# A change to a kernel

A Trainium2 kernel in raw Bass. Each change is traced through the code before it is run; then its result is given, and at the end why.

## The inputs

The reference program's inputs, by name, type and shape:

~~~text
L0_attn_x: float32 [4, 1024, 256]
L0_attn_W_DQ: float32 [256, 64]
L0_attn_W_UQ: float32 [64, 256]
L0_attn_W_QR: float32 [64, 128]
L0_attn_W_DKV: float32 [256, 64]
L0_attn_W_UK: float32 [64, 256]
L0_attn_W_UV: float32 [64, 256]
L0_attn_W_KR: float32 [256, 8]
L0_attn_W_O: float32 [256, 256]
L0_ffn_Wg: float32 [256, 8]
L0_ffn_W1: float32 [8, 256, 512]
L0_ffn_b1: float32 [8, 512]
L0_ffn_W2: float32 [8, 512, 256]
L0_ffn_b2: float32 [8, 256]
~~~

## The kernel

This version passes the check below. Parts that the changes do not touch are left out, as marked.

~~~python
from contextlib import ExitStack
import concourse.bass as bass
import numpy as np
from concourse import mybir
ALU = mybir.AluOpType
ACT = mybir.ActivationFunctionType
AX = mybir.AxisListType
F32 = mybir.dt.float32
F32R = mybir.dt.float32r
I32 = mybir.dt.int32
U32 = mybir.dt.uint32
P = 128
B, S, D = 4, 1024, 256
HEADS, DH, DR, LAT = 16, 16, 8, 64
QUAD = 32
GROUPS = HEADS // 4
TILES = S // P
CHUNK = 512
CHUNKS = S // CHUNK
DT = D // P
FIRST_CONSTS = 3
CONSTS = 11
DVE_MAIN_STEPS, DVE_LATE_STEPS = 8, 48
WEIGHT_LOADS = 2 * 8 + 2
STACK_DMAS = 8
E, TOPK, HID = 8, 2, 512
FT = HID // P
EPS = 1e-5
SCALE = float(DH + DR) ** -0.5
CLIP = 80.0
EXP_LO = float(np.exp(-CLIP * SCALE))
EXP_HI = float(np.exp(CLIP * SCALE))
TOKENS = B * S
REGION = TOKENS + P
SPARE = E * REGION
MOE_TILES = (TOKENS * TOPK + E * (P - 1)) // P + 1
assert MOE_TILES % 2 == 0
ROW = D + 2
DUMMY = 2 * P
UNITS = [(g, c, kt, hp) for g in range(GROUPS) for c in range(CHUNKS)
         for kt in range(4 * c + 4) for hp in range(2)]
NU = len(UNITS)
PER_G = NU // GROUPS
C0 = 8
LAG = 6
S_SLOTS, P_SLOTS = 3, LAG + 2
POOL_BEHIND = 1
def offset_in_chunk(c, kt):
    return max(0, kt - 4 * c) * P
def is_diag(u):
    _, c, kt, _ = UNITS[u]
    return kt >= 4 * c
def behind(b, u, k, before):
    if u >= k:
        return b, u - k
    return (b - 1, NU + u - k) if before else None
MASKS_BEFORE = [sum(is_diag(v) for v in range(u)) for u in range(NU + 1)]
N_MASK = MASKS_BEFORE[NU]
MISC = {}
def place(kind, group, positions, first=0):
    for n, i in enumerate(positions):
        assert group * PER_G + i not in MISC
        MISC[group * PER_G + i] = (kind, n + first)
PLAN = dict(proj=[1, 3, 8, 9], ot=[6, 16], at=[10, 12, 17, 20], wo=[11, 14, 19, 22], x1t=[10, 12, 14, 17], lg=[11, 13, 15, 18], x_t=[19, 20, 21, 22], rk=[11], c_t=[14, 18], kr=[19, 20, 21, 22], v=[10, 11, 12, 13])
RSTD_AT, NORM_AT, ROUTE_AT, EXP_AT, GATES_AT, POS_AT, SCATTER_AT = 24, 24, 43, 47, 51, 59, 62
# ... lines 66 to 71 left out
ACT_TAKES = ("x_t", "c_t", "v", "at", "x1t")
LATE = ("at", "wo", "x1t", "lg", "rk")
NEXT = ("x_t", "c_t", "kr", "v")
JOBS = {"proj": 16, "ot": 8, "at": 4, "wo": 4, "x1t": 4, "lg": 4, "rk": 1, "x_t": 4, "c_t": 2,
        "kr": 4, "v": 4}
PROLOGUE = ([("x_t", 0), ("x_t", 1), ("c_t", 0), ("kr", 0), ("proj", 0), ("kr", 1), ("x_t", 2), ("x_t", 3),
             ("proj", 1), ("c_t", 1), ("kr", 2), ("proj", 2), ("kr", 3), ("proj", 3)]
            + [("v", n) for n in range(4)])
EPILOGUE = [("at", 0), ("at", 1), ("wo", 0), ("wo", 1), ("ot", 7), ("at", 2), ("at", 3), ("wo", 2), ("wo", 3),
            ("x1t", 0), ("x1t", 1), ("lg", 0), ("lg", 1), ("rk", 0),
            ("x1t", 2), ("x1t", 3), ("lg", 2), ("lg", 3), ("rk", 1)]
def tiles_of(h):
    return range(TILES) if h is None else range(h * TILES // 2, (h + 1) * TILES // 2)
def span(h):
    tiles = tiles_of(h)
    return slice(tiles[0], tiles[-1] + 1)
def part(b, h, per_batch=1):
    if h is None:
        return (b + 1) * per_batch
    return b * per_batch + (h + 1) * max(per_batch // 2, 1)
class Tally:
    def __init__(self):
        self.n, self.reg, self.start, self.per, self.at = 0, None, 0, 0, 0
    def value(self):
        return self.n if self.reg is None else (self.reg - self.start) * self.per + self.n
    def next(self):
        self.n += 1
        return self.value()
    def enter(self, reg, start, per):
        self.reg, self.start, self.per, self.at = reg, start, per, self.n
    def leave(self, iterations):
        assert self.n - self.at == self.per, f"{self.n - self.at} steps in the loop"
        self.n, self.reg = self.at + iterations * self.per, None
def layer(nc, x, w_dq, w_uq, w_qr, w_dkv, w_uk, w_uv, w_kr, w_o, wg, w1, b1, w2, b2,
          c_ident, c_sel, c_rope, c_tri, c_iota, out, dbg=None):
    ctx = ExitStack()
    with ctx:
        def sem(name):
            return ctx.enter_context(nc.semaphore(name))
        psum_scope = ExitStack()
        def psum(name, shape, where=None):
            return (where or psum_scope).enter_context(nc.psum_tensor(name, shape, F32))
        x1_d = dbg[0] if dbg else nc.dram_tensor("x1_scratch", (TOKENS, D), F32).ap()
        xs_d = dbg[1] if dbg else nc.dram_tensor("expert_in_scratch", (SPARE + P, ROW), F32).ap()
        ys_d = nc.dram_tensor("expert_out_scratch", (DUMMY + TOPK * TOKENS, D), F32).ap()
        keep = ctx
        def sb(name, shape, dt=F32, where=None):
            return (where or keep).enter_context(nc.sbuf_tensor(name, shape, dt))
# ... lines 120 to 170 left out
        A = attn_scope
# ... lines 172 to 195 left out
        def piece(at, *shape):
            view = scratch[:, at:at + int(np.prod(shape))]
            return view if len(shape) == 1 else view.rearrange("p (a b) -> p a b", a=shape[0])
        NT = MOE_TILES
        EXPERT, READ = range(2)
# ... lines 201 to 228 left out
        def bank_for(kind, n, sequence):
            if sequence is None:
                return misc[:]
            i = sequence.index((kind, n)) % (2 * S_SLOTS)
            return scores[:, i // 2, i % 2, :]
        x_tiles = x.rearrange("b (n t p) d -> (b n) p t d", t=2, p=P)
        x_batch = x.rearrange("b (t p) d -> b p t d", p=P)
        x1_batch = x1_d.rearrange("(b t p) d -> b p t d", b=B, p=P)
        with nc.Block() as block:
            @block.sync
            def _(sp):
                n = 0
                def const(dst, src):
                    nonlocal n
                    n += 1
                    sp.dma_start(dst, src).then_inc(s_first if n <= FIRST_CONSTS else s_const, 16)
# ... lines 245 to 265 left out
                def x_in_load(b, m):
                    sp.wait_ge(ready["x_t"], b * 4 + m - 1)
                    sp.nop(nofuse=True)
                    sp.dma_start(x_in[:, m % 2], x_tiles[b * 4 + m]).then_inc(s_xin[m % 2], 16)
                def stack(b, g):
                    sp.wait_ge(s_lo, (b * GROUPS + g + 1) * 4)
                    sp.nop(nofuse=True)
                    if not (isinstance(b, int) and b * GROUPS + g < 2):
                        sp.wait_ge(s_qk, (b * GROUPS + g - 1) * PER_G)
                    for j in range(4):
                        for r in range(4):
                            q_part, k_part = r // 2, 2 + r % 2
                            sp.dma_start(stacks[QUAD * r:QUAD * (r + 1), g % 2, j].bitcast(F32),
                                         home[QUAD * j:QUAD * (j + 1), q_part:k_part + 1:k_part - q_part, :].bitcast(F32)
                                         ).then_inc(s_stack[j // 2], 16)
                def body(b, late, nxt):
                    if late:
                        if not (isinstance(b, int) and b < 2):
                            sp.wait_ge(s_x1st, 16 * (b - 1))
                            sp.nop(nofuse=True)
                            sp.wait_ge(s_scat, 256 * (b - 1))
                        sp.nop(nofuse=True)
                        sp.dma_start(z[:, :, 0:D], x_batch[b - 1]).then_inc(s_z, 16)
                    stack(b, 1)
# ... lines 290 to 292 left out
                    if late:
                        sp.wait_ge(s_x1, 8 * b)
                        sp.nop(nofuse=True)
                        sp.dma_start(x1_batch[b - 1], z[:, :, 0:D]).then_inc(s_x1st, 16)
                    stack(b, 2)
                    if nxt:
# ... lines 299 to 326 left out
                sp.wait_ge(s_x1, 8 * B)
                sp.dma_start(x1_batch[B - 1], z[:, :, 0:D]).then_inc(s_x1st, 16)
                sp.wait_ge(tails_ready, 1)
                for e in range(E):
                    row = sp.value_load(tail_row[0:1, e:e + 1], min_val=0, max_val=SPARE - P)
                    sp.dma_start(xs_d[bass.ds(row, P), :], zero_rows[:]).then_inc(tails_zero, 16)
                sp.wait_ge(tails_zero, 16 * E)
                sp.wait_ge(s_spare, 16)
# ... lines 335 to 338 left out
            def _(pe):
                last = {}
                def job(kind, n, b, sequence=None):
# ... lines 342 to 372 left out
                    elif kind == "proj":
                        g, c, is_k = n // 4, (n % 4) // 2, n % 2
                        pe.wait_ge(taken["c_t"], b * 2 + c + 1)
                        rows = slice(LAT, P) if is_k else slice(0, LAT)
                        mm = nc.tensor.matmul(misc, wup[rows, g].rearrange("p j d -> p (j d)"),
                                              c_t[rows, c * CHUNK:(c + 1) * CHUNK], start=True, stop=True)
                    elif kind == "ot":
                        pe.wait_ge(s_acc, b * 8 + n + 1)
# ... lines 381 to 497 left out
            @block.scalar
            def _(act):
                def exp(b, u):
                    _, c, kt, _ = UNITS[u]
                    o = offset_in_chunk(c, kt)
                    act.wait_ge(s_qk, b * NU + u + 1)
                    if not (isinstance(b, int) and b == 0 and u < P_SLOTS):
                        act.wait_ge(s_pv, b * (NU // 2) + (u - P_SLOTS) // 2 + 1)
                    nc.scalar.activation(p_sb[:, u % P_SLOTS, :, o:CHUNK], scores[:, u % S_SLOTS, :, o:CHUNK],
                                         ACT.Exp, scale=SCALE).then_inc(s_exp, 1)
                def evac(kind, n, b, sequence=None):
                    act.wait_ge(ready[kind], b * JOBS[kind] + n + 1)
                    misc = bank_for(kind, n, sequence)
                    m2 = misc.rearrange("p (a n) -> p a n", a=2)
                    if kind == "x_t":
                        if not (isinstance(b, int) and b == 0):
                            act.wait_ge(ready["kr"], b * 4)
                        to = x_t[:, :, n * 2 * P:(n + 1) * 2 * P]
                    elif kind == "c_t":
                        if not (isinstance(b, int) and b == 0):
                            act.wait_ge(ready["proj"], b * 16)
                            act.wait_ge(ready["v"], b * 4)
                        to, m2 = c_t[:, n * CHUNK:(n + 1) * CHUNK], misc
                    elif kind == "v":
                        if not (isinstance(b, int) and b == 0):
                            act.wait_ge(s_vcopy, b)
                            act.wait_ge(s_pv, (b - 1) * (NU // 2) + (GROUPS - 1) * PER_G // 2)
                        last_g = (GROUPS - 1) * 4
                        vh = m2.rearrange("p t (h d) -> p t h d", d=DH)
                        nc.scalar.copy(v_aug[:, 2 * n:2 * n + 2, 0:last_g, 0:DH], vh[:, :, 0:last_g, :])
                        to, m2 = v_new[:, 2 * n:2 * n + 2, :], m2[:, :, last_g * DH:]
                    elif kind == "at":
                        if n >= 2:
                            act.wait_ge(ready["wo"], b * 4 + n - 1)
                        else:
                            act.wait_ge(ready["ot"], b * 8 + 7)
                        to = attn_t[:, n % 2, :, :]
                    elif kind == "x1t":
                        if n >= 2:
                            act.wait_ge(ready["lg"], b * 4 + n - 1)
                        to = x1_t[:, n % 2, :, :]
                    nc.scalar.copy(to, m2).then_inc(taken[kind], 1)
                def acc_out(b, n):
                    units = PER_G * (n // 2) + (C0 if n % 2 == 0 else PER_G)
                    act.wait_ge(s_pv, (b * NU + units) // 2 if isinstance(b, int) else b * (NU // 2) + units // 2)
                    if not (isinstance(b, int) and b == 0 and n < 2):
                        act.wait_ge(ready["ot"], b * 8 + n - 1)
                    nc.scalar.copy(o_t[:, n % 2, :], acc[:]).then_inc(s_acc, 1)
                def router_exp(b, h=None):
                    act.wait_ge(s_dexp, part(b, h))
                    nc.scalar.activation(ex[:, span(h)].rearrange("p t e -> p (t e)"),
                                         dlt[:, span(h)].rearrange("p t e -> p (t e)"), ACT.Exp).then_inc(s_eexp, 1)
# ... lines 550 to 570 left out
                body(0, False, True)
                with act.Fori(1, B - 1) as b:
                    body(b, True, True)
                body(B - 1, True, False)
# ... lines 575 to 582 left out
            def _(dve):
                main, late_t = Tally(), Tally()
                def evac(kind, n, b, sequence=None):
# ... lines 586 to 610 left out
                    elif kind == "ot":
# ... lines 612 to 615 left out
                        nc.vector.reciprocal(recip[:], m4[:, :, :, DH]).then_inc(c_main, 1)
                        dve.wait_ge(c_main, main.next())
                        nc.vector.tensor_tensor(
                            attn[:, 4 * c:4 * c + 4, g * 4 * DH:(g + 1) * 4 * DH].rearrange("p i (j d) -> p i j d", j=4),
                            m4[:, :, :, 0:DH], recip[:].unsqueeze(3).to_broadcast([P, 4, 4, DH]), ALU.mult
                        ).then_inc(taken[kind], 1)
                    elif kind == "wo":
# ... lines 623 to 626 left out
                        for t in range(2 * n, 2 * n + 2):
                            nc.vector.bn_stats(stats[:, t, :], z[:, t, 0:D]).then_inc(c_late, 1)
                            v = late_t.next()
                        dve.wait_ge(c_late, v)
                        dve.nop(nofuse=True)
                        for t in range(2 * n, 2 * n + 2):
                            nc.vector.bn_aggr(mv[:, t, :], stats[:, t, :]).then_inc(s_stat, 1)
# ... lines 634 to 642 left out
                def step(ins):
                    ins.then_inc(c_late, 1)
                    dve.wait_ge(c_late, late_t.next())
                def top_two(b, h=None):
                    ts, tiles = span(h), tiles_of(h)
                    sh = [P, len(tiles), E]
                    dve.wait_ge(taken["lg"], part(b, h, 4))
                    if not (isinstance(b, int) and b == 0):
                        dve.wait_ge(s_eexp, b)
                        dve.wait_ge(ready["rk"], b)
                    dve.nop(nofuse=True)
                    for t in tiles:
                        nc.vector.max(top[:, t, :], lg[:, t, :]).then_inc(c_late, 1)
                        v = late_t.next()
                    dve.wait_ge(c_late, v)
                    dve.nop(nofuse=True)
                    for t in tiles:
                        nc.vector.max_index(topi[:, t, :], top[:, t, :], lg[:, t, :]).then_inc(c_late, 1)
                        v = late_t.next()
                    nc.vector.tensor_tensor(dlt[:, ts], top[:, ts], top[:, ts, 0:1].to_broadcast(sh),
                                            ALU.subtract).then_inc(s_dexp, 1)
                    dve.wait_ge(c_late, v)
                    step(nc.vector.tensor_copy(topf[:, ts, 0:TOPK], topi[:, ts, 0:TOPK]))
                    for k in range(TOPK):
                        nc.vector.tensor_tensor(hot[:, k, ts], iota[:, 0:E].unsqueeze(1).to_broadcast(sh),
                                                topf[:, ts, k:k + 1].to_broadcast(sh),
                                                ALU.is_equal).then_inc(c_late, 1)
                        v = late_t.next()
                    dve.wait_ge(c_late, v)
                    nc.vector.tensor_tensor(hots[:, ts], hot[:, 0, ts], hot[:, 1, ts], ALU.add).then_inc(s_hot, 1)
                def gates_of(b, h=None):
                    ts = span(h)
                    dve.wait_ge(s_eexp, part(b, h))
                    step(nc.vector.tensor_reduce(den[:, ts].rearrange("p t o -> p (t o)"), ex[:, ts], AX.X, ALU.add))
                    step(nc.vector.reciprocal(den[:, ts], den[:, ts]))
                    step(nc.vector.tensor_tensor(gate_all[:, b, :, ts].rearrange("p k t -> p t k"), ex[:, ts, 0:TOPK],
                                                 den[:, ts].to_broadcast([P, len(tiles_of(h)), TOPK]), ALU.mult))
                def positions(b, h=None):
# ... lines 681 to 691 left out
                    if not (isinstance(b, int) and b == 0):
                        dve.wait_ge(s_scat, b * 256)
                    dve.nop(nofuse=True)
                    step(nc.vector.tensor_copy(z[:, ts, D:D + 1], token[:, ts]))
                    step(nc.vector.tensor_copy(z[:, ts, D + 1:D + 2], topf[:, ts, 0:1]))
# ... lines 697 to 699 left out
                def norm(b, t, h=None):
                    if t == tiles_of(h)[0]:
                        dve.wait_ge(s_rstd, part(b, h))
                    nc.vector.tensor_scalar(z[:, t, 0:D], z[:, t, 0:D], mv[:, t, 0:1], rstd[:, t, :],
                                            ALU.subtract, ALU.mult).then_inc(s_x1, 1)
                def clip(b, u):
                    _, c, kt, _ = UNITS[u]
                    o = offset_in_chunk(c, kt)
                    dve.wait_ge(s_exp, b * NU + u + 1)
                    pp = p_sb[:, u % P_SLOTS, :, o:CHUNK]
                    nc.vector.tensor_scalar(pp, pp, EXP_LO, EXP_HI, ALU.max, ALU.min).then_inc(s_clip, 1)
                def v_place(b):
                    if not (isinstance(b, int) and b == 0):
                        dve.wait_ge(s_pv, b * (NU // 2))
                    dve.wait_ge(taken["v"], (b + 1) * 4)
                    nc.vector.tensor_copy(v_aug[:, :, (GROUPS - 1) * 4:, 0:DH],
                                          v_new[:].rearrange("p t (h d) -> p t h d", d=DH)).then_inc(s_vcopy, 1)
# ... lines 717 to 749 left out
                def tables():
                    counts = load[:, 0, :]
                    steps = Tally()
                    def step(ins):
                        ins.then_inc(c_tab, 1)
                        dve.wait_ge(c_tab, steps.next())
                    step(nc.vector.tensor_scalar(row_shift, iota[:, 0:E], float(REGION), None, ALU.mult))
                    nc.vector.tensor_tensor(tail_row[:], counts, row_shift, ALU.add).then_inc(tails_ready, 1)
# ... lines 758 to 792 left out
                nc.vector.tensor_scalar(region0[:], iota[:, 0:E], float(REGION), None, ALU.mult).then_inc(c_main, 1)
                dve.wait_ge(c_main, main.next())
                nc.vector.tensor_scalar(token[:].rearrange("p t o -> p (t o)"), iota[:, 0:TILES], float(P),
                                        float(DUMMY + TOKENS - S), ALU.mult, ALU.add).then_inc(c_main, 1)
                dve.wait_ge(c_main, main.next())
                nc.vector.tensor_scalar(token[:].rearrange("p t o -> p (t o)"),
                                        token[:].rearrange("p t o -> p (t o)"), lane, None, ALU.add).then_inc(c_main, 1)
                dve.wait_ge(c_main, main.next())
                nc.vector.memset(acc[:], 0.0).then_inc(s_setup, 1)
                for kind, n in PROLOGUE:
# ... lines 803 to 830 left out
                tables()
            @block.gpsimd
            def _(pool):
                chain = Tally()
                def low_part(b, n):
                    c, is_k = (n % 4) // 2, n % 2
                    cs = slice(c * CHUNK, (c + 1) * CHUNK)
                    pool.wait_ge(s_hi, b * 16 + n + 1)
                    nc.gpsimd.tensor_tensor(home[:, 2 * is_k + 1, cs], full[:, is_k, :],
                                            home[:, 2 * is_k, cs].bitcast(F32), ALU.subtract).then_inc(s_lo, 1)
                def mask(b, u):
                    _, c, kt, _ = UNITS[u]
                    o = offset_in_chunk(c, kt)
                    pool.wait_ge(s_clip, b * NU + u + 1)
                    pool.nop(nofuse=True)
                    pp = p_sb[:, u % P_SLOTS, :, o:o + P]
                    nc.gpsimd.affine_select(out=pp, in_=pp, compare_op=ALU.is_ge, fill=0.0, base=0,
                                            pattern=[[0, 2], [1, P]], channel_multiplier=-1).then_inc(s_mask, 1)
                def rstd_of(b, h=None):
                    ts = span(h)
                    pool.wait_ge(s_stat, part(b, h, TILES))
                    pool.nop(nofuse=True)
                    nc.gpsimd.tensor_scalar(rstd[:, ts], mv[:, ts, 1:2], EPS, None, ALU.add).then_inc(c_pool, 1)
                    pool.wait_ge(c_pool, chain.next())
                    nc.gpsimd.tensor_tensor(rstd[:, ts], rstd[:, ts], expo[:, ts], ALU.pow).then_inc(s_rstd, 1)
                def scatter(b, n, h=None):
                    k, t = n % 2, n // 2
                    if t == tiles_of(h)[0] and k == 0:
                        pool.wait_ge(s_posr, part(b, h))
                        pool.wait_ge(s_x1, part(b, h, TILES))
                        pool.nop(nofuse=True)
                    nc.gpsimd.indirect_dma_start(
                        out=xs_d, out_offset=bass.IndirectOffsetOnAxis(ap=pos[:, k, t:t + 1], axis=0),
                        in_=z[:, t, :], in_offset=None).then_inc(s_scat, 16)
                def body(b, late, nxt):
                    for u in range(NU):
# ... lines 867 to 870 left out
                            elif nxt:
                                low_part(b + 1, n)
                        if late and u == RSTD_AT:
                            rstd_of(b - 1)
                        if late and SCATTER_AT <= u < SCATTER_AT + 2 * TILES:
                            scatter(b - 1, u - SCATTER_AT)
                        at = behind(b, u, POOL_BEHIND, late)
                        if at and is_diag(at[1]):
                            mask(*at)
                nc.gpsimd.memset(wup[:], 0.0).then_inc(s_zero, 1)
                nc.gpsimd.memset(wkr[:], 0.0).then_inc(s_zero, 1)
                nc.gpsimd.memset(v_aug[:], 1.0).then_inc(s_pool0, 1)
                nc.gpsimd.memset(expo[:], -0.5).then_inc(s_pool0, 1)
                nc.gpsimd.memset(load[:], 0.0).then_inc(s_pool0, 1)
                for n in range(4):
                    low_part(0, n)
                body(0, False, True)
                with pool.Fori(1, B - 1) as b:
                    chain.enter(b, 1, 1)
                    body(b, True, True)
                chain.leave(B - 2)
                body(B - 1, True, False)
                for u in range(NU - POOL_BEHIND, NU):
                    mask(B - 1, u)
                for h in range(2):
                    rstd_of(B - 1, h)
                for h in range(2):
                    for n in range(h * TILES, (h + 1) * TILES):
                        scatter(B - 1, n, h)
        psum_scope.close()
        attn_scope.close()
        s_xs = [sem(f"rows_loaded{i}") for i in range(2)]
        s_xsT_ps, s_xsT = sem("rows_t_in_psum"), sem("rows_t_ready")
        s_h_ps, s_h = sem("hidden_in_psum"), sem("hidden_ready")
        s_hT_ps, s_hT = sem("hidden_t_in_psum"), sem("hidden_t_ready")
        s_y_ps, s_y = sem("expert_out_in_psum"), sem("expert_out_ready")
        s_yst = [sem(f"expert_out_stored{i}") for i in range(2)]
        s_dest = sem("destinations_ready")
        c_dest = sem("destination_chain")
        s_res = [sem(f"residual_loaded{i}") for i in range(2)]
        rows = sb("rows", [P, 2, TOPK, TILES, D])
        res = sb("res", [P, 2, TILES, D])
        moe_scope = ExitStack()
        M = moe_scope
        xs = sb("xs", [P, 2, ROW], where=M)
        mine = sb("mine", [P, 2, 1], where=M)
        destf = sb("destf", [P, MOE_TILES], where=M)
        dest = sb("dest", [P, 2, 1], U32, where=M)
        dummy = sb("padding_rows", [P, 2, 1], where=M)
        xs_t = sb("xs_t", [P, 2, DT, P], where=M)
        h = sb("h", [P, 2, HID], where=M)
        h_t = sb("h_t", [P, 2, FT, P], where=M)
        y = sb("y", [P, 2, D], where=M)
        ps_x = [psum(f"ps_x{i}", [P, CHUNK], M) for i in range(2)]
        ps_h = [psum(f"ps_h{i}", [P, CHUNK], M) for i in range(2)]
        ps_t = [psum(f"ps_t{i}", [P, CHUNK], M) for i in range(2)]
        ps_y = [psum(f"ps_y{i}", [P, CHUNK], M) for i in range(2)]
        LOOP_END = MOE_TILES - 2
        with nc.Block() as block:
            @block.sync
            def _(sp):
                def load_rows(n, slot, first=False):
                    row = sp.value_load(table[0:1, READ, bass.ds(n, 1)], min_val=0, max_val=SPARE)
                    if not first:
                        sp.wait_ge(s_xsT_ps, n - 1)
                        sp.wait_ge(c_dest, 2 * n - 2)
                    sp.nop(nofuse=True)
                    sp.dma_start(xs[:, slot, :], xs_d[bass.ds(row, P), :]).then_inc(s_xs[slot], 16)
                load_rows(0, 0, True)
                load_rows(1, 1, True)
                for i in range(2):
                    sp.dma_start(res[:, i], x1_batch[i]).then_inc(s_res[i], 16)
                with sp.Fori(1, MOE_TILES // 2) as pair:
                    load_rows(2 * pair, 0)
                    load_rows(2 * pair + 1, 1)
            @block.tensor
            def _(pe):
                def rows_t(n, slot, first=False):
                    pe.wait_ge(s_xs[slot], 16 * (n // 2 + 1) if isinstance(n, int) else (n - slot) * 8 + 16)
                    if not first:
                        pe.wait_ge(s_xsT, n - 1)
                    for dt in range(DT):
                        mm = nc.tensor.transpose(ps_x[slot][:, dt * P:(dt + 1) * P],
                                                 xs[:, slot, dt * P:(dt + 1) * P], ident[:])
                    mm.then_inc(s_xsT_ps, 1)
                def up(n, slot, first=False):
                    e = pe.value_load(table[0:1, EXPERT, bass.ds(n, 1)], min_val=0, max_val=E - 1)
                    pe.wait_ge(s_xsT, n + 1)
                    if not first:
                        pe.wait_ge(s_h, n - 1)
                    for dt in range(DT):
                        mm = nc.tensor.matmul(ps_h[slot][:, :], xs_t[:, slot, dt, :], w1_sb[:, e, dt, :],
                                              start=dt == 0, stop=dt == DT - 1)
                    mm.then_inc(s_h_ps, 1)
                def hidden_t(n, slot, first=False):
                    pe.wait_ge(s_h, n + 1)
                    if not first:
                        pe.wait_ge(s_hT, n - 1)
                    for f in range(FT):
                        mm = nc.tensor.transpose(ps_t[slot][:, f * P:(f + 1) * P],
                                                 h[:, slot, f * P:(f + 1) * P], ident[:])
                    mm.then_inc(s_hT_ps, 1)
                def down(n, slot, first=False):
                    e = pe.value_load(table[0:1, EXPERT, bass.ds(n, 1)], min_val=0, max_val=E - 1)
                    pe.wait_ge(s_hT, n + 1)
                    if not first:
                        pe.wait_ge(s_y, n - 1)
                    for f in range(FT):
                        mm = nc.tensor.matmul(ps_y[slot][:, 0:D], h_t[:, slot, f, :], w2_sb[:, e, f, :],
                                              start=f == 0, stop=f == FT - 1)
                    mm.then_inc(s_y_ps, 1)
                rows_t(0, 0, True)
                def turn(n, slot):
                    static = isinstance(n, int)
                    if not static or n < MOE_TILES:
                        up(n, slot, static and n < 2)
                    if not static or 1 <= n <= MOE_TILES:
                        hidden_t(n - 1, 1 - slot, static and n < 3)
                    if not static or n + 1 < MOE_TILES:
                        rows_t(n + 1, 1 - slot, static and n < 1)
                    if not static or n >= 2:
                        down(n - 2, slot, static and n < 4)
                for n in range(4):
                    turn(n, n % 2)
                with pe.Fori(2, LOOP_END // 2) as pair:
                    for k in range(2):
                        turn(2 * pair + k, k)
                for n in range(LOOP_END, MOE_TILES + 2):
                    turn(n, n % 2)
            @block.scalar
            def _(act):
                def rows_out(n, slot, first=False):
                    act.wait_ge(s_xsT_ps, n + 1)
                    if not first:
                        act.wait_ge(s_h_ps, n - 1)
                    nc.scalar.copy(xs_t[:, slot].rearrange("p t n -> p (t n)"), ps_x[slot][:, 0:D]).then_inc(s_xsT, 1)
                def relu_out(n, slot, first=False):
                    act.wait_ge(s_hT_ps, n + 1)
                    if not first:
                        act.wait_ge(s_y_ps, n - 1)
                    nc.scalar.activation(h_t[:, slot].rearrange("p t n -> p (t n)"), ps_t[slot][:, :],
                                         ACT.Relu).then_inc(s_hT, 1)
                rows_out(0, 0, True)
                rows_out(1, 1, True)
                relu_out(0, 0, True)
                rows_out(2, 0)
                relu_out(1, 1, True)
                rows_out(3, 1)
                with act.Fori(1, LOOP_END // 2) as pair:
                    for k in range(2):
                        n = 2 * pair
                        relu_out(n + k, k)
                        rows_out(n + k + 2, k)
                for n in range(MOE_TILES - 2, MOE_TILES):
                    relu_out(n, n % 2)
            @block.vector
            def _(dve):
                def hidden(n, slot, first=False):
                    e = dve.value_load(table[0:1, EXPERT, bass.ds(n, 1)], min_val=0, max_val=E - 1)
                    dve.wait_ge(s_h_ps, n + 1)
                    if not first:
                        dve.wait_ge(s_hT_ps, n - 1)
                    static = isinstance(n, int)
                    dve.wait_ge(s_xs[slot], 16 * (n // 2 + 1) if static else (n - slot) * 8 + 16)
                    nc.vector.tensor_tensor(mine[:, slot], xs[:, slot, D + 1:D + 2],
                                            tile_expert[:, bass.ds(n, 1)], ALU.is_equal).then_inc(c_dest, 1)
                    dve.wait_ge(c_dest, 2 * n + 1)
                    nc.vector.scalar_tensor_tensor(destf[:, bass.ds(n, 1)], mine[:, slot], float(-TOKENS),
                                                   xs[:, slot, D:D + 1], ALU.mult, ALU.add).then_inc(c_dest, 1)
                    nc.vector.tensor_tensor(h[:, slot, :], ps_h[slot][:, :], b1_sb[:, e, :], ALU.add).then_inc(s_h, 1)
                def expert_out(n, slot, first=False):
                    e = dve.value_load(table[0:1, EXPERT, bass.ds(n, 1)], min_val=0, max_val=E - 1)
                    dve.wait_ge(s_y_ps, n + 1)
                    if not first:
                        dve.wait_ge(s_yst[slot], (n - slot) * 8)
                    dve.wait_ge(c_dest, 2 * n + 2)
                    nc.vector.tensor_tensor(dest[:, slot], destf[:, bass.ds(n, 1)], dummy[:, slot],
                                            ALU.max).then_inc(s_dest, 1)
                    nc.vector.tensor_tensor(y[:, slot, :], ps_y[slot][:, 0:D], b2_sb[:, e, :], ALU.add).then_inc(s_y, 1)
                for slot in range(2):
                    nc.vector.tensor_scalar(dummy[:, slot], lane, float(slot * P), None, ALU.add)
                hidden(0, 0, True)
                hidden(1, 1, True)
                hidden(2, 0)
                expert_out(0, 0, True)
                hidden(3, 1)
                expert_out(1, 1, True)
                with dve.Fori(2, MOE_TILES // 2) as pair:
                    for k in range(2):
                        n = 2 * pair
                        hidden(n + k, k)
                        expert_out(n + k - 2, k)
                for n in range(MOE_TILES - 2, MOE_TILES):
                    expert_out(n, n % 2)
            @block.gpsimd
            def _(pool):
                def store_rows(n, slot):
                    pool.wait_ge(s_y, n + 1)
                    pool.wait_ge(s_dest, n + 1)
                    pool.nop(nofuse=True)
                    nc.gpsimd.indirect_dma_start(
                        out=ys_d, out_offset=bass.IndirectOffsetOnAxis(ap=dest[:, slot], axis=0),
                        in_=y[:, slot, :], in_offset=None).then_inc(s_yst[slot], 16)
                with pool.Fori(0, MOE_TILES // 2) as pair:
                    store_rows(2 * pair, 0)
                    store_rows(2 * pair + 1, 1)
                for slot in range(2):
                    pool.wait_ge(s_yst[slot], 8 * MOE_TILES)
        moe_scope.close()
        s_rows = [[sem(f"rows_loaded{i}{hf}") for hf in range(2)] for i in range(2)]
        s_gate = sem("batch_gates_ready")
        s_sum = sem("sums_ready")
        s_st = sem("final_stats_ready")
        s_rs = sem("final_rstd_ready")
        s_o = sem("out_ready")
        s_ost = [sem(f"out_stored{i}") for i in range(2)]
        c_fin, c_fp = sem("final_chain"), sem("final_pool_chain")
        F = ExitStack()
        gate_cur = sb("gate_cur", [P, 2, TOPK, TILES], where=F)
        fst = sb("fst", [P, 2, TILES, 6], where=F)
        fmv = sb("fmv", [P, 2, TILES, 2], where=F)
        frs = sb("frs", [P, 2, TILES, 1], where=F)
        shift = sb("shift", [P, 2, TILES, 1], where=F)
        fexpo = sb("fexpo", [P, TILES, 1], where=F)
        HALF = TILES // 2
        out_pairs = out.rearrange("(n i) (t p) d -> i n p t d", i=2, p=P)
        ys_batch = ys_d[DUMMY:DUMMY + TOPK * TOKENS, :].rearrange("(k b t p) d -> k b p t d", k=TOPK, b=B, p=P)
        def half(hf):
            return slice(hf * HALF, (hf + 1) * HALF)
        with nc.Block() as block:
            @block.sync
            def _(sp):
                def load(b):
                    i = b % 2
                    for hf in range(2):
                        if b >= 2:
                            sp.wait_ge(s_sum, (b - 2) * TILES + (hf + 1) * HALF)
                        for k in range(TOPK):
                            sp.dma_start(rows[:, i, k, half(hf), :], ys_batch[k, b, :, half(hf), :]
                                         ).then_inc(s_rows[i][hf], 16)
                    if b >= 2:
                        sp.wait_ge(s_ost[i], 32)
                        sp.dma_start(res[:, i], x1_batch[b]).then_inc(s_res[i], 16)
                for b in range(B):
                    load(b)
                for i in range(2):
                    sp.wait_ge(s_ost[i], B * 16)
            @block.scalar
            def _(act):
                with act.Fori(0, B // 2) as pair:
                    for i in range(2):
                        b = 2 * pair + i
                        for hf in range(2):
                            act.wait_ge(s_rs, b * 2 + hf + 1)
                            for t in range(hf * HALF, (hf + 1) * HALF):
                                nc.scalar.activation(res[:, i, t, :], res[:, i, t, :], ACT.Identity,
                                                     bias=shift[:, i, t, :], scale=frs[:, i, t, :]).then_inc(s_o, 1)
                            act.wait_ge(s_o, b * TILES + (hf + 1) * HALF)
                            act.nop(nofuse=True)
                            act.dma_start(out_pairs[i, pair, :, half(hf), :], res[:, i, half(hf), :]
                                          ).then_inc(s_ost[i], 16)
            @block.gpsimd
            def _(pool):
                nc.gpsimd.memset(fexpo[:], -0.5).then_inc(c_fp, 1)
                pool.wait_ge(c_fp, 1)
                chain = Tally()
                chain.next()
                with pool.Fori(0, B // 2) as pair:
                    chain.enter(pair, 0, 12)
                    for i in range(2):
                        for hf in range(2):
                            ts = half(hf)
                            pool.wait_ge(s_st, (2 * pair + i) * TILES + (hf + 1) * HALF)
                            pool.nop(nofuse=True)
                            nc.gpsimd.tensor_scalar(frs[:, i, ts], fmv[:, i, ts, 1:2], EPS, None, ALU.add
                                                    ).then_inc(c_fp, 1)
                            nc.gpsimd.tensor_scalar(shift[:, i, ts], fmv[:, i, ts, 0:1], -1.0, None, ALU.mult
                                                    ).then_inc(c_fp, 1)
                            chain.next()
                            pool.wait_ge(c_fp, chain.next())
                            pool.nop(nofuse=True)
                            nc.gpsimd.tensor_tensor(frs[:, i, ts], frs[:, i, ts], fexpo[:, ts], ALU.pow
                                                    ).then_inc(c_fp, 1)
                            pool.wait_ge(c_fp, chain.next())
                            pool.nop(nofuse=True)
                            nc.gpsimd.tensor_tensor(shift[:, i, ts], shift[:, i, ts], frs[:, i, ts], ALU.mult
                                                    ).then_inc(s_rs, 1)
                chain.leave(B // 2)
            @block.vector
            def _(dve):
                steps = Tally()
                def sum_half(b, i, hf):
                    tiles = range(hf * HALF, (hf + 1) * HALF)
                    dve.wait_ge(s_rows[i][hf], (b - i) * 16 + 32)
                    for k, signal in enumerate((c_fin, s_sum)):
                        for t in tiles:
                            nc.vector.scalar_tensor_tensor(
                                res[:, i, t, :], rows[:, i, k, t, :], gate_cur[:, i, k, t:t + 1], res[:, i, t, :],
                                ALU.mult, ALU.add).then_inc(signal, 1)
                            if k == 0:
                                v = steps.next()
                        if k == 0:
                            dve.wait_ge(c_fin, v)
                    dve.wait_ge(s_sum, b * TILES + (hf + 1) * HALF)
                    for t in tiles:
                        nc.vector.bn_stats(fst[:, i, t, :], res[:, i, t, :]).then_inc(c_fin, 1)
                        v = steps.next()
                    dve.wait_ge(c_fin, v)
                    dve.nop(nofuse=True)
                    for t in tiles:
                        nc.vector.bn_aggr(fmv[:, i, t, :], fst[:, i, t, :]).then_inc(s_st, 1)
                with dve.Fori(0, B // 2) as pair:
                    steps.enter(pair, 0, 4 * TILES)
                    for i in range(2):
                        b = 2 * pair + i
                        nc.vector.tensor_copy(gate_cur[:, i].rearrange("p k t -> p (k t)"),
                                              gate_all[:, b].rearrange("p k t -> p (k t)")).then_inc(s_gate, 1)
                        dve.wait_ge(s_gate, b + 1)
                        dve.wait_ge(s_res[i], pair * 16 + 16)
                        sum_half(b, i, 0)
                        sum_half(b, i, 1)
                steps.leave(B // 2)
        F.close()
def constants():
    ident = np.eye(P, dtype=np.float32)
    sel = np.zeros((P, P), np.float32)
    for d in range(DR):
        for j in range(4):
            for half in range(2):
                to = QUAD * j + DH + DR * half + d
                sel[DH + d, to] = sel[DH + DR + d, to] = 1.0
    inv = np.float32(10000.0) ** (-np.arange(0, DR, 2, dtype=np.float32) / np.float32(DR))
    ang = np.arange(S, dtype=np.float32)[:, None] * inv.astype(np.float32)
    cos, sin = np.cos(ang).T, np.sin(ang).T
    rope = np.ones((P, S), np.float32)
    for j in range(4):
        for d in range(DR):
            rope[QUAD * j + DH + d] = cos[d // 2]
            rope[QUAD * j + DH + DR + d] = sin[d // 2] if d % 2 else -sin[d // 2]
    tri = np.stack([np.triu(np.ones((P, P), np.float32), 1), np.ones((P, P), np.float32)])
    iota = np.zeros((P, MOE_TILES + 1), np.float32)
    iota[:, 0:MOE_TILES] = np.arange(MOE_TILES)
    iota[:, MOE_TILES] = np.arange(P)
    return {"ident": ident, "sel": sel, "rope": rope, "tri": tri, "iota": iota}
_INS = ["L0_attn_x", "L0_attn_W_DQ", "L0_attn_W_UQ", "L0_attn_W_QR", "L0_attn_W_DKV", "L0_attn_W_UK",
        "L0_attn_W_UV", "L0_attn_W_KR", "L0_attn_W_O", "L0_ffn_Wg", "L0_ffn_W1", "L0_ffn_b1",
        "L0_ffn_W2", "L0_ffn_b2"]
def kernel(**inputs):
    import concourse.bacc as _bacc
    from concourse.bass_utils import run_bass_kernel_spmd as _run
    nc = _bacc.Bacc("TRN2", target_bir_lowering=False, num_devices=1)
    arrays, args = {}, []
    given = {name: np.ascontiguousarray(inputs[name]) for name in _INS} | constants()
    for name, a in given.items():
        arrays[f"in_{name}_dram"] = a
        args.append(nc.dram_tensor(f"in_{name}_dram", a.shape, mybir.dt.from_np(a.dtype), kind="ExternalInput").ap())
    out = nc.dram_tensor("out_0_dram", (B, S, D), F32, kind="ExternalOutput").ap()
    layer(nc, *args, out)
    r = _run(nc, [arrays], core_ids=[0])
    return r.results[0]["out_0_dram"]
~~~

## The check

Each version is built for the chip and then run in the instruction-level simulator with its race detector on. The run must end, and the outputs must be finite and agree with the reference within bounds. A version can fail by a data race, a semaphore race, a deadlock, NaN or inf, wrong values, a read of memory that it has not written, or a refusal by the build. The simulator fills memory that was never written with NaN and refuses most reads of bytes that still belong to an earlier tile. The race detector takes semaphore waits and drains, with what follows from them, as order. Queue order serves between TensorE's matmuls and transposes, except in the row-tile case below; on another engine it does not order a compute instruction's write after an earlier compute instruction's read, whatever the distance. It also counts as data races, when nothing orders them, two engines on one PSUM bank and 32-partition quadrant, reads included; two matmuls from different row tiles of one tiling mode into one bank and quadrant; and two Pool instructions in which different Q7 cores both read or both write the same 16 partitions, the cores being counted from each operand's start partition. A wait on an engine's compute instruction covers its earlier compute instructions. Most reads of SBUF or PSUM bytes last written under another tensor's name are refused, padding included.

## Change 1, to the kernel above

~~~diff
--- before.py
+++ after.py
@@ -907,9 +907,9 @@
         s_yst = [sem(f"expert_out_stored{i}") for i in range(2)]
         s_dest = sem("destinations_ready")
         c_dest = sem("destination_chain")
-        s_res = [sem(f"residual_loaded{i}") for i in range(2)]
+        s_res = sem("residuals_loaded")
         rows = sb("rows", [P, 2, TOPK, TILES, D])
-        res = sb("res", [P, 2, TILES, D])
+        res = sb("res", [P, B, TILES, D])
         moe_scope = ExitStack()
         M = moe_scope
         xs = sb("xs", [P, 2, ROW], where=M)
@@ -938,8 +938,8 @@
                     sp.dma_start(xs[:, slot, :], xs_d[bass.ds(row, P), :]).then_inc(s_xs[slot], 16)
                 load_rows(0, 0, True)
                 load_rows(1, 1, True)
-                for i in range(2):
-                    sp.dma_start(res[:, i], x1_batch[i]).then_inc(s_res[i], 16)
+                for b in range(B):
+                    sp.dma_start(res[:, b], x1_batch[b]).then_inc(s_res, 16)
                 with sp.Fori(1, MOE_TILES // 2) as pair:
                     load_rows(2 * pair, 0)
                     load_rows(2 * pair + 1, 1)
@@ -1083,7 +1083,7 @@
         s_st = sem("final_stats_ready")
         s_rs = sem("final_rstd_ready")
         s_o = sem("out_ready")
-        s_ost = [sem(f"out_stored{i}") for i in range(2)]
+        s_ost = sem("out_stored")
         c_fin, c_fp = sem("final_chain"), sem("final_pool_chain")
         F = ExitStack()
         gate_cur = sb("gate_cur", [P, 2, TOPK, TILES], where=F)
@@ -1095,6 +1095,9 @@
         HALF = TILES // 2
         out_pairs = out.rearrange("(n i) (t p) d -> i n p t d", i=2, p=P)
         ys_batch = ys_d[DUMMY:DUMMY + TOPK * TOKENS, :].rearrange("(k b t p) d -> k b p t d", k=TOPK, b=B, p=P)
+        FREE = 2 * TILES
+        def batch_rows(b):
+            return res[:].rearrange("p b t d -> p (b t) d")[:, bass.ds(b * TILES, TILES), :]
         def half(hf):
             return slice(hf * HALF, (hf + 1) * HALF)
         with nc.Block() as block:
@@ -1108,13 +1111,9 @@
                         for k in range(TOPK):
                             sp.dma_start(rows[:, i, k, half(hf), :], ys_batch[k, b, :, half(hf), :]
                                          ).then_inc(s_rows[i][hf], 16)
-                    if b >= 2:
-                        sp.wait_ge(s_ost[i], 32)
-                        sp.dma_start(res[:, i], x1_batch[b]).then_inc(s_res[i], 16)
                 for b in range(B):
                     load(b)
-                for i in range(2):
-                    sp.wait_ge(s_ost[i], B * 16)
+                sp.wait_ge(s_ost, 2 * B * 16)
             @block.scalar
             def _(act):
                 with act.Fori(0, B // 2) as pair:
@@ -1123,18 +1122,17 @@
                         for hf in range(2):
                             act.wait_ge(s_rs, b * 2 + hf + 1)
                             for t in range(hf * HALF, (hf + 1) * HALF):
-                                nc.scalar.activation(res[:, i, t, :], res[:, i, t, :], ACT.Identity,
+                                nc.scalar.activation(batch_rows(b)[:, t, :], batch_rows(b)[:, t, :], ACT.Identity,
                                                      bias=shift[:, i, t, :], scale=frs[:, i, t, :]).then_inc(s_o, 1)
-                            act.wait_ge(s_o, b * TILES + (hf + 1) * HALF)
+                            act.wait_ge(s_o, FREE + b * TILES + (hf + 1) * HALF)
                             act.nop(nofuse=True)
-                            act.dma_start(out_pairs[i, pair, :, half(hf), :], res[:, i, half(hf), :]
-                                          ).then_inc(s_ost[i], 16)
+                            act.dma_start(out_pairs[i, pair, :, half(hf), :], batch_rows(b)[:, half(hf), :]
+                                          ).then_inc(s_ost, 16)
             @block.gpsimd
             def _(pool):
-                nc.gpsimd.memset(fexpo[:], -0.5).then_inc(c_fp, 1)
-                pool.wait_ge(c_fp, 1)
+                nc.gpsimd.memset(fexpo[:], -0.5).then_inc(s_o, FREE)
+                pool.wait_ge(s_o, FREE)
                 chain = Tally()
-                chain.next()
                 with pool.Fori(0, B // 2) as pair:
                     chain.enter(pair, 0, 12)
                     for i in range(2):
@@ -1159,21 +1157,24 @@
             @block.vector
             def _(dve):
                 steps = Tally()
+                dve.wait_ge(s_res, 16 * B)
                 def sum_half(b, i, hf):
                     tiles = range(hf * HALF, (hf + 1) * HALF)
                     dve.wait_ge(s_rows[i][hf], (b - i) * 16 + 32)
                     for k, signal in enumerate((c_fin, s_sum)):
                         for t in tiles:
                             nc.vector.scalar_tensor_tensor(
-                                res[:, i, t, :], rows[:, i, k, t, :], gate_cur[:, i, k, t:t + 1], res[:, i, t, :],
+                                batch_rows(b)[:, t, :], rows[:, i, k, t, :], gate_cur[:, i, k, t:t + 1],
+                                batch_rows(b)[:, t, :],
                                 ALU.mult, ALU.add).then_inc(signal, 1)
                             if k == 0:
                                 v = steps.next()
                         if k == 0:
                             dve.wait_ge(c_fin, v)
                     dve.wait_ge(s_sum, b * TILES + (hf + 1) * HALF)
+                    dve.nop(nofuse=True)
                     for t in tiles:
-                        nc.vector.bn_stats(fst[:, i, t, :], res[:, i, t, :]).then_inc(c_fin, 1)
+                        nc.vector.bn_stats(fst[:, i, t, :], batch_rows(b)[:, t, :]).then_inc(c_fin, 1)
                         v = steps.next()
                     dve.wait_ge(c_fin, v)
                     dve.nop(nofuse=True)
@@ -1186,7 +1187,7 @@
                         nc.vector.tensor_copy(gate_cur[:, i].rearrange("p k t -> p (k t)"),
                                               gate_all[:, b].rearrange("p k t -> p (k t)")).then_inc(s_gate, 1)
                         dve.wait_ge(s_gate, b + 1)
-                        dve.wait_ge(s_res[i], pair * 16 + 16)
+                        dve.wait_ge(s_o, FREE + (b - 1) * TILES)
                         sum_half(b, i, 0)
                         sum_half(b, i, 1)
                 steps.leave(B // 2)
~~~

### Trace

**1. The diff, hunk by hunk.**
- `s_res` goes from a list of two semaphores to one.
- `res` goes from `[P, 2, TILES, D]` to `[P, B, TILES, D]`.
- In block 2, SP loads all four `x1_batch[b]` into `res[:, b]`.
- `s_ost` becomes one semaphore.
- `FREE = 16` and `batch_rows(b)` (register-offset view of `res`) are new.
- In block 3, SP loses the `s_ost[i]` wait and the `res` reload. Its final wait becomes `s_ost >= 128`.
- ACT uses `batch_rows(b)` and shifts its `s_o` waits by `FREE`.
- On Pool, the `fexpo` memset raises `s_o` by 16, and `c_fp` loses its first step.
- DVE waits once for `s_res >= 64`, uses `batch_rows(b)`, gains a `nop`, and waits on `s_o` per batch.

**2. Space.** `res` grows from 2\*8\*256\*4 = 16384 to 32768 bytes per partition. `rows` takes 32768.
- The MoE scope takes 2064 (`xs`) + 288 (`destf`, 72 tiles) + 2048 + 4096 + 4096 + 2048 and a few dozen bytes, about 14.7 KB.
- From their indexing, `w1_sb` needs 32768, `w2_sb` 32768, `b1_sb` 16384 and `b2_sb` 8192.
- These come to roughly 170 KB against about 208 KiB usable, the figure in the Trainium skill's SBUF page.

Other resident declarations are left out, so no exact total can be formed, but the printed part leaves room.

**3. Early read of x1.** Batches 2 and 3 were read in block 3 and are now read at the start of block 2. Can `x1_batch[3]` be read before SP's `sp.dma_start(x1_batch[B - 1], z[:, :, 0:D]).then_inc(s_x1st, 16)` lands? The Trainium skill's DMA page says queue placement does not order a dependent DMA, so SP's queue alone is no answer. Lines 335 to 337, at the end of SP's block 1, are not printed. Blocks 2 and 3 are printed whole, and neither waits on `s_x1st`. The earlier version read `x1_batch[3]` in block 3 and passed, so whatever orders that store must act by the end of block 1. The moved load is also behind that point, which answers the question.

**4. New bytes of `res`.** Who writes `res[:, 2]` and `res[:, 3]` before their first read? The block 2 loop writes every `res[:, b]` in full. The first reader is the k = 0 `scalar_tensor_tensor`, behind `dve.wait_ge(s_res, 16 * B)`, which is 64. Four DMAs at 16 each make exactly 64. No partial value is waited on, so mixed completions cannot satisfy it early.

**5. The view.** `res` flattened is `p (b t) d` with 32 rows. `bass.ds(b * TILES, TILES)` starts at 0, 8, 16 and 24 for b = 0 to 3 and ends at 32 at most. Partitions stay in dim 0. Indexing `[:, t, :]` or `[:, half(hf), :]` stays inside the eight rows. Register-indexed operands already exist on DVE (`destf[:, bass.ds(n, 1)]`, `gate_all[:, b]`) and on a DMA (`x_batch[b - 1]`). On ACT's compute instructions the printed part has none, but the operand remains an ordinary SBUF fp32 pattern. The `scale` and `bias` operands stay static.

**6. The `s_o` ledger.** Pool: `memset(fexpo[:], -0.5).then_inc(s_o, FREE)` takes it from 0 to 16. ACT adds 8 per batch: 24, 32, 40, 48. Could ACT add before Pool's 16 and let some wait pass wrongly? ACT first waits `s_rs >= 1`. Pool raises `s_rs` only after `pool.wait_ge(s_o, FREE)`. Hence every ACT increment follows the memset, and the two sources are ordered.

Values of DVE's wait `FREE + (b - 1) * TILES`:
- b = 0: 8, met by the memset.
- b = 1: 16, met by the memset.
- b = 2: 24, all eight activations of batch 0.
- b = 3: 32, batches 0 and 1.

ACT's own waits are 16+4 = 20, 24, ..., 48, each meeting its own half's last activation. No waiting cycle exists: Pool's memset needs nothing, DVE's batch 2 needs ACT's batch 0, and that needs DVE's batch 0.

**7. The increment of 16 on a compute instruction.** The Trainium skill's overview lists compute semaphores as stepping by 1. Does 16 on a memset get refused? `then_inc` takes a count, and no printed line or tool message shows a refusal of another count. The operand itself is plain. This remains a residual build risk, without a line that shows failure.

**8. Removed waits.** SP's `s_ost[i] >= 32`, followed by the reload and DVE's `s_res[i]` wait, also guarded slot reuse of `fst`, `fmv`, `frs` and `shift` two batches later. Each is tested at b = 2, i = 0:
- `shift` and `frs`: Pool writes them after `s_st`, which DVE raises after `s_o >= 24`. ACT's batch 0 reads are complete.
- `fmv`: `bn_aggr` of batch 2 follows `s_o >= 24`. That covers ACT, whose `s_rs` waits cover Pool's reads of `fmv`.
- `fst`: batch 0's `bn_aggr` raised `s_st`, which Pool waited on, and the same chain leads back to DVE. The write after read is ordered.
- `gate_cur`: its copy stands before the `s_o` wait. Its earlier readers are the batch 0 STTs; `dve.wait_ge(s_sum, b * TILES + (hf + 1) * HALF)` covered them.

At b = 3 the same holds with 32.

**9. `rows` and `s_rows`.** SP's `s_sum` waits for b >= 2 are kept: 4 and 8 for batch 2, 12 and 16 for batch 3. They follow DVE's earlier `s_rows` waits of 32, so the next 32 increments are ordered behind those waits. Nothing else hung on the deleted SP wait.

**10. In-place work on `res`.** The k = 1 STT follows the wait on `c_fin`; `bn_stats` follows the `s_sum` wait. ACT's overwrite follows `s_st`, then `s_rs`, so `bn_stats` has read. The output DMA follows its `s_o` wait, and no reload overwrites a batch any more. The added `nop` sits between that `s_sum` wait and `bn_stats` and changes no data order.

**11. Tallies.** Pool's `c_fp` now begins at 0. Each half adds 3 (two `tensor_scalar`, one `pow`), with waits at 2 and 3, then 5 and 6, up to 12. The second pair starts at 12 and waits at 14 and 15. `chain.enter(pair, 0, 12)` matches without the dropped `chain.next()`. `fexpo` is read after `s_o >= 16`, so the memset has completed. DVE's `steps` stay 8 per half, 32 per pair, equal to `4 * TILES`.

**12. The end.** There are two output DMAs per batch, eight in all, 128 increments; `sp.wait_ge(s_ost, 2 * B * 16)` asks for 128. The run finishes.

**13. Weighing.** No race, missed count or hang was found. The riskiest new access is the early read of `x1_batch[3]` in block 2, closed by the fact that blocks 2 and 3 contain no `s_x1st` wait for the former read to rely on. For slot reuse, the closing line is `dve.wait_ge(s_o, FREE + (b - 1) * TILES)`. What remains is the builder's view of the 16 on a memset and of register offsets on ACT. The forecast is a pass.

Verdict before the run: it passes the check (chance of passing: 77 in 100).

### Result

The version passed the check.

## Why change 1 passed

A near version failed with a data race:

~~~text
RaceCondition: Single-core race (core 0)
WRITE(frs) without proper synchronization with prior op READ(frs) which is Activation instruction #654, but this WRITE is only synchronized with Activation instructions through #653.
Prior Instruction I-9011 : ACT Activation out=[dt.float32@res_set:R[Activation_tmp_9009][[8192, 128], [1, 256]]] in=[dt.float32@res_set:R[Activation_tmp_9009][[8192, 128], [1, 256]], dt.float32@shift_set:[[16, 128], [1, 1]], dt.float32@frs_set:[[16, 128], [1, 1]], 0] func=ActivationFunctionType.Identity  update:S[out_ready]++1
[cut]
~~~

From that version to this one:

~~~diff
--- before.py
+++ after.py
@@ -1096,5 +1096,5 @@
         out_pairs = out.rearrange("(n i) (t p) d -> i n p t d", i=2, p=P)
         ys_batch = ys_d[DUMMY:DUMMY + TOPK * TOKENS, :].rearrange("(k b t p) d -> k b p t d", k=TOPK, b=B, p=P)
-        FREE = 4
+        FREE = 2 * TILES
         def batch_rows(b):
             return res[:].rearrange("p b t d -> p (b t) d")[:, bass.ds(b * TILES, TILES), :]
@@ -1121,9 +1121,9 @@
                         b = 2 * pair + i
                         for hf in range(2):
-                            act.wait_ge(s_rs, FREE + b * 2 + hf + 1)
+                            act.wait_ge(s_rs, b * 2 + hf + 1)
                             for t in range(hf * HALF, (hf + 1) * HALF):
                                 nc.scalar.activation(batch_rows(b)[:, t, :], batch_rows(b)[:, t, :], ACT.Identity,
                                                      bias=shift[:, i, t, :], scale=frs[:, i, t, :]).then_inc(s_o, 1)
-                            act.wait_ge(s_o, b * TILES + (hf + 1) * HALF)
+                            act.wait_ge(s_o, FREE + b * TILES + (hf + 1) * HALF)
                             act.nop(nofuse=True)
                             act.dma_start(out_pairs[i, pair, :, half(hf), :], batch_rows(b)[:, half(hf), :]
@@ -1131,6 +1131,6 @@
             @block.gpsimd
             def _(pool):
-                nc.gpsimd.memset(fexpo[:], -0.5).then_inc(s_rs, FREE)
-                pool.wait_ge(s_rs, FREE)
+                nc.gpsimd.memset(fexpo[:], -0.5).then_inc(s_o, FREE)
+                pool.wait_ge(s_o, FREE)
                 chain = Tally()
                 with pool.Fori(0, B // 2) as pair:
@@ -1188,5 +1188,5 @@
                                               gate_all[:, b].rearrange("p k t -> p (k t)")).then_inc(s_gate, 1)
                         dve.wait_ge(s_gate, b + 1)
-                        dve.wait_ge(s_rs, FREE + (b - 2) * 2 + 2)
+                        dve.wait_ge(s_o, FREE + (b - 1) * TILES)
                         sum_half(b, i, 0)
                         sum_half(b, i, 1)
~~~

The weak point is reuse of `frs` and `shift` slot `i` two batches later. In the passing kernel SP's `sp.wait_ge(s_ost[i], 32)`, the reload of `res` and DVE's `s_res[i]` wait tied DVE's batch 2 to ACT's finished batch 0. The change deletes that chain and puts `dve.wait_ge(s_o, FREE + (b - 1) * TILES)` in its place. At b = 2 it asks 16 + 8 = 24: the memset's 16 plus all eight batch 0 activations. At b = 3 it asks 32. Pool writes the slot only after `s_st`, which DVE raises behind that wait, so ACT's reads are done.

The near version has `dve.wait_ge(s_rs, FREE + (b - 2) * 2 + 2)` with `FREE = 4`. At b = 2 that is 6: the memset's 4 plus Pool's own two halves of batch 0. It shows that Pool produced `frs`, not that ACT read it. The message says so: WRITE(frs) against READ(frs) by Activation #654, synchronised only through #653. The writer is likely Pool's `tensor_scalar` into `frs[:, i, ts]`; the write is not printed by instruction. The deciding rule, that a write after another engine's read needs a wait chain from that read, comes from the check and the message.

The trace in hindsight. The forecast was right. Steps 6 and 8 decided it: 8, 16, 24 and 32 recount correctly, and step 8 names the pair `frs`/`shift` that the near version broke. Step 3 rests on left-out lines: that "whatever orders that store must act by the end of block 1" does not exclude help from the boundary between blocks 2 and 3. The run now shows the early load of `x1_batch[3]` clean in the checker. Step 2's total stays partial, but the build found room. Step 7's doubt about a count of 16 on a memset is settled for the build and simulator only; the Trainium skill's overview lists steps of 1, and a chip run is not run. Step 5's register offsets on ACT were accepted as well. Step 13 ranks the x1 read above slot reuse; the near run shows slot reuse was the nearer danger.

To carry over. When a change removes a buffer reload whose waits also freed other double-buffered slots, check that the replacement wait counts the last reader's completions, here ACT's `s_o`, or a signal that a wait chain puts behind them, and not merely the producer's own signal.
